# A change to a kernel

A Trainium2 kernel in raw Bass for eight cores. Each change is traced through the code before it is run; then its result is given, and at the end why.

## The inputs

From the reference program:

~~~python
kernel_name = 'mk_audio_tower_d1_tok_audfeat512_r4_d1e34b'
~~~

The reference program's inputs, by name, type and shape, before any split over the cores:

~~~text
x: float32 [32, 256, 23]
L0_tok_W: float32 [128, 115]
L0_tok_b: float32 [128]
L0_tok_gamma: float32 [128]
L0_tok_beta: float32 [128]
L0_attn_W_dq: float32 [128, 64]
L0_attn_W_uq: float32 [64, 128]
L0_attn_W_qr: float32 [64, 16]
L0_attn_W_dkv: float32 [128, 85]
L0_attn_W_ukv: float32 [85, 256]
L0_attn_W_kr: float32 [128, 16]
L0_attn_W_o: float32 [128, 128]
L0_attn_q_ln_g: float32 [64]
L0_attn_q_ln_b: float32 [64]
L0_attn_kv_ln_g: float32 [85]
L0_attn_kv_ln_b: float32 [85]
L0_ffn_gw1: float32 [128, 64]
L0_ffn_gb1: float32 [64]
L0_ffn_gw2: float32 [64, 8]
L0_ffn_gb2: float32 [8]
L0_ffn_we1: float32 [8, 128, 256]
L0_ffn_be1: float32 [8, 256]
L0_ffn_we2: float32 [8, 256, 128]
L0_ffn_be2: float32 [8, 128]
~~~

## The kernel

This version passes the check below. Parts that the changes do not touch are left out, as marked.

~~~python
from contextlib import ExitStack
import numpy as np
import concourse.bass as bass
from concourse import mybir
F32 = mybir.dt.float32
F32R = mybir.dt.float32r
BF16 = mybir.dt.bfloat16
ALU = mybir.AluOpType
ACT = mybir.ActivationFunctionType
AX = mybir.AxisListType
CORES = 8
B_ALL, T_IN, D_IN = 32, 256, 23
B = B_ALL // CORES
CTX = 5
T = T_IN - (CTX - 1)
TILE = T // 2
K_IN = CTX * D_IN
K_PAD = 120
D = 128
N_TOK = B * T
CH = 2 * T
N_CH = N_TOK // CH
CONV_CH = B_ALL * T // CH
CT = CH // TILE
HEADS, DH, R = 8, 16, 2
DQ = DH + R
Q_PROJ, KV_PROJ = D // 2, 2 * D // 3
ROT = HEADS * R
EXPERTS, HID = 8, 256
EPS = 1e-5
SCALE = float(1.0 / np.sqrt(np.float32(DQ)))
STACK = 3 * DQ
SLOT = 64
PROJ_W = 3 * D + 4 * ROT
STAT_W = D + Q_PROJ + KV_PROJ + 1
FRAME_PARTS = (1, 1, 2, 3, 3, 3, 3)
RING = 3
FOLD = 10
W_PIECES = 8
UNITS = N_CH * EXPERTS
ACTS = 8
WIDE = 256
GROUPS = ((0, 1), (1, B))
WARM = (8, 5, 8, 3, 8, 11, 6, 8, 8, 4)
PREPARED = 10
PACK = (("wdq", D, Q_PROJ), ("wdkv", D, KV_PROJ + 1), ("wkr", D, 2 * ROT), ("wo_t", D, D), ("eye", 128, 128),
        ("centre", D, D), ("wq_raw", Q_PROJ, D + 2 * ROT), ("wk_raw", KV_PROJ, 2 * D), ("q_gb", Q_PROJ, 2),
        ("kv_gb", KV_PROJ, 2))
FFN_PACK = (("be1", D, 2 * EXPERTS), ("be2", D, EXPERTS), ("gw1", D, 64), ("gb1", 64, 1), ("gw2", 65, EXPERTS))
TOKEN_PACK = (("trig", TILE, 2 * 4 * ROT), ("rank", TILE, EXPERTS))
R_EXP, R_DIFF, R_END = 2, 13, 24
def width(pack):
    return sum(cols for _, _, cols in pack)
def columns(tile, pack):
    views, at = {}, 0
    for name, rows, cols in pack:
        views[name] = tile[0:rows, at:at + cols]
        at += cols
    return views
def wait(eng, sem, value):
    if value > 0:
        eng.wait_ge(sem, value)
def build(nc, A, out):
    ctx = ExitStack()
    with ctx:
        def sb(name, shape, dt=F32, where=ctx):
            return where.enter_context(nc.sbuf_tensor(name, shape, dt))
        def sem(name):
            return ctx.enter_context(nc.semaphore(name))
# ... lines 70 to 74 left out
        masks = sb("masks", [TILE, 5, TILE], BF16)
        bkv_wide = sb("bkv_wide", [KV_PROJ, TILE])
        idle = sb("idle", [128, 512], BF16)
        pick = sb("pick", [D, EXPERTS, D], F32R)
        be2_two = sb("be2_two", [D, D])
        be2_hi = sb("be2_hi", [D, D], F32R)
        be2_lo = sb("be2_lo", [D, D], F32R)
        vecs = sb("vecs", [D, 16])
        bn = sb("bn", [D, CONV_CH, 6])
        bn_mv = sb("bn_mv", [D, 2])
# ... lines 85 to 91 left out
        cell = sb("cell", [128, 2])
        held = sb("held", [1, 2])
        eye_r = sb("eye_r", [TILE, TILE], F32R)
# ... lines 95 to 110 left out
        xl = sb("xl", [D, N_TOK], F32R)
        rt = [sb(f"rt{i}", [TILE, CT, EXPERTS]) for i in range(6)]
        rs = sb("rs", [TILE, 6, CT])
        cat = sb("cat", [TILE, CT, D], F32R)
        comb_t = [sb(f"comb_t{c}", [D, CH], F32R) for c in range(N_CH)]
        st2 = sb("st2", [TILE, 4, CT])
        xn = sb("xn", [TILE, CT, D])
        gh = sb("gh", [65, CH])
        total = [sb(f"total{i}", [D, CH]) for i in range(N_CH)]
        x_tok = [sb(f"x_tok{i}", [TILE, 2, 2, HEADS, DQ]) for i in range(2)]
        rope = [sb(f"rope{i}", [TILE, 2, 2, 2, ROT]) for i in range(2)]
        stack_mem = [sb(f"stack{i}", [128, 8 * T + WIDE - T], F32R) for i in range(3)]
        stack = [x[:, 0:8 * T].rearrange("p (s j t) -> p s j t", s=2, j=4) for x in stack_mem]
        neg_max = [sb(f"neg_max{i}", [TILE, 2, 2, 4]) for i in range(2)]
        neg_max_t = [sb(f"neg_max_t{i}", [HEADS, T], F32R) for i in range(2)]
        sq2 = sb("sq2", [TILE, CT, D])
        wk_g = sb("wk_g", [KV_PROJ, 2 * D])
        with ExitStack() as raw_mem:
            w1_raw = sb("w1_raw", [D, EXPERTS * HID], where=raw_mem)
            pick_raw = sb("pick_raw", [2 * EXPERTS, EXPERTS, D], where=raw_mem)
            ones = sb("ones", [128, TILE], where=raw_mem)
            bq_wide = sb("bq_wide", [Q_PROJ, TILE], where=raw_mem)
            yq_t = sb("yq_t", [Q_PROJ, D], where=raw_mem)
            yk_t = sb("yk_t", [KV_PROJ, D], where=raw_mem)
            wq_g = sb("wq_g", [Q_PROJ, D + 2 * ROT], where=raw_mem)
        act_f = [sb(f"act_f{i}", [D, 2, CH]) for i in range(4)]
        with ExitStack() as conv_mem:
            def cb(name, shape, dt=F32):
                return sb(name, shape, dt, conv_mem)
# ... lines 140 to 151 left out
        o_rec = sb("o_rec", [TILE, 16, 1])
        o_tok = sb("o_tok", [TILE, 2, D])
        o_feat = sb("o_feat", [D, T])
        W, F, K = columns(pack, PACK), columns(ffn_pack, FFN_PACK), columns(token_pack, TOKEN_PACK)
        wdq, wdkv, wkr, wo_t, eye, centre = (W[n] for n in ("wdq", "wdkv", "wkr", "wo_t", "eye", "centre"))
        wq_raw, wk_raw, q_gb, kv_gb = (W[n] for n in ("wq_raw", "wk_raw", "q_gb", "kv_gb"))
        be1, be2, gw1, gb1, gw2 = (F[n] for n in ("be1", "be2", "gw1", "gb1", "gw2"))
# ... lines 159 to 162 left out
        ps = ctx.enter_context(nc.psum_tensor("ps", [128, 8, 512], F32))
        def bank(k, rows, cols, at=0):
            return ps[0:rows, k, at:at + cols]
        def spread_bank(n):
            return BC + (n % 2 if n > EXPERTS else 0)
        TR = 0
        Y = (0, 4, 0, 0)
        S, P, M0, M1 = 2, 4, 6, 7
        G = (0, 1)
        BC, UP = 0, 2
        def score_bank(b, k):
            return TR if (b, k) == (B - 1, 1) else S
        def score_t_bank(b, k):
            return S if (b, k) in ((B - 2, 2), (B - 1, 1)) else P
        DOWN = (6, 7)
        OUT = ((M0, 0), (M0, 0), (M1, 256), (M1, 256))
        (s_conv_in, s_pack, s_token, s_masks, s_ffn_in, s_pick, s_raw1, s_raw2, s_pool_c, s_idle, s_rowsum, s_wide, s_prepared, s_prep, s_fold, s_fold_hi,
         s_fold_lo, s_conv, s_relu, s_bn, s_normed, s_normed1, s_hs_hi, s_hs_lo, s_hs_lo1, s_stat, s_square, s_proj,
         s_scaled, s_x, s_pool, s_rope, s_slot_hi, s_slot_lo, s_tr, s_tr_act, s_tr_dve, s_score, s_max, s_mt, s_mt_out,
         s_m_dma0, s_m_dma1, s_st, s_exp, s_masked, s_v, s_pv, s_o_out, s_ot, s_rec, s_o_norm, s_nt, s_nt_out, s_wo,
         s_resid, s_cen, s_sq2, s_chain2, s_var2, s_pow, s_root, s_varis, s_xn, s_xt, s_xh, s_xl, s_gate, s_gh, s_logit, s_router, s_rexp,
         s_ct, s_ct_out, s_bc, s_up, s_gelu, s_down, s_weighed, s_total, s_out0, s_out1, s_wsplit,
         s_gsplit, s_picked, s_be2, s_cell, s_blank) = (sem(n) for n in (
            "s_conv_in s_pack s_token s_masks s_ffn_in s_pick s_raw1 s_raw2 s_pool_c s_idle s_rowsum s_wide s_prepared s_prep s_fold s_fold_hi "
            "s_fold_lo s_conv s_relu s_bn s_normed s_normed1 s_hs_hi s_hs_lo s_hs_lo1 s_stat s_square s_proj "
            "s_scaled s_x s_pool s_rope s_slot_hi s_slot_lo s_tr s_tr_act s_tr_dve s_score s_max s_mt s_mt_out "
            "s_m_dma0 s_m_dma1 s_st s_exp s_masked s_v s_pv s_o_out s_ot s_rec s_o_norm s_nt s_nt_out s_wo "
            "s_resid s_cen s_sq2 s_chain2 s_var2 s_pow s_root s_varis s_xn s_xt s_xh s_xl s_gate s_gh s_logit s_router s_rexp "
            "s_ct s_ct_out s_bc s_up s_gelu s_down s_weighed s_total s_out0 s_out1 s_wsplit "
            "s_gsplit s_picked s_be2 s_cell s_blank").split())
        s_frames = [sem(f"s_frames{k}") for k in range(len(FRAME_PARTS))]
        s_m_dma, s_out = (s_m_dma0, s_m_dma1), (s_out0, s_out1)
        def relu_out(c):
            return relu_own[:, c * CH:c * CH + CH] if c < N_CH else relu_other[c % RING][:, :]
        def group_tiles(g):
            return slice(2 * GROUPS[g][0], 2 * GROUPS[g][1])
        def group(x, g):
            return x[:, GROUPS[g][0] * T:GROUPS[g][1] * T]
        def chunk(x, c):
            return x[:, c * CH:c * CH + CH]
        block = ctx.enter_context(nc.Block())
        @block.sync
        def _(sp):
            at = 0
            for n, s_part_in in zip(FRAME_PARTS, s_frames):
                cols = slice(at * CH, (at + n) * CH)
                sp.dma_start(frames[:, cols], A["frames"][:, cols]).then_inc(s_part_in, 16)
                at += n
            sp.dma_start(pick_raw[:, :, :], A["pick"]).then_inc(s_pick, 16)
            sp.dma_start(token_pack[:, :], A["token_pack"]).then_inc(s_token, 16)
            sp.dma_start(masks[:, :, :], A["masks"]).then_inc(s_masks, 16)
            sp.dma_start(w1_raw[:, :], A["we1"]).then_inc(s_raw1, 16)
            sp.dma_start(w2[:, :], A["we2"]).then_inc(s_raw2, 16)
            sp.dma_start(ffn_pack[:, :], A["ffn_pack"]).then_inc(s_ffn_in, 16)
            for b in range(B):
                p = b % 2
                sp.wait_ge(s_mt_out, b + 1)
                for half in range(2):
                    row = SLOT * half + STACK
                    sp.dma_start(stack[b % 3][row:row + 1, 0, :, :].bitcast(F32),
                                 neg_max_t[p][4 * half:4 * half + 4, :].bitcast(F32)).then_inc(s_m_dma[p], 16)
            for c in range(N_CH):
                halves = 1 + c // (N_CH - 1)
                for k in range(halves):
                    cols = slice(k * CH // halves, (k + 1) * CH // halves)
                    sp.wait_ge(s_total, 1 + c + k)
                    sp.dma_start(chunk(out, c)[:, cols], total[c][:, cols]).then_inc(s_out[c], 16)
            for c in range(N_CH):
                sp.wait_ge(s_out[c], 16 * (1 + c // (N_CH - 1)))
        @block.gpsimd
        def _(pool):
            pool.memset(held[:, :], 0.0)
            pool.memset(cell[:, 0:1], 0.0).then_inc(s_cell, 1)
            pool.memset(cell[:, 1:2], 1.0).then_inc(s_cell, 1)
            pool.memset(ones[:, :], 1.0).then_inc(s_pool_c, 1)
            pool.wait_ge(s_pool_c, 1)
            pool.memset(gh[64:65, :], 1.0).then_inc(s_pool_c, 1)
            pool.wait_ge(s_pool_c, 2)
            pool.memset(half4[:, :], -0.5).then_inc(s_pool_c, 1)
            pool.wait_ge(s_cell, 2)
            pool.wait_ge(s_pool_c, 3)
            for b in range(2):
                for side in range(2):
# ... lines 246 to 252 left out
                def step(ins):
                    nonlocal done
                    done += 1
                    ins.then_inc(s_prepared, 1)
                    pool.wait_ge(s_prepared, done)
# ... lines 258 to 270 left out
            def split_weights(k):
                if k == 0:
                    pool.wait_ge(s_raw1, 16)
                n = EXPERTS * HID // W_PIECES
                cols = slice(k * n, k * n + n)
                pool.tensor_copy(w1_hi[:, cols], w1_raw[:, cols]).then_inc(s_wsplit, 1)
                pool.wait_ge(s_wsplit, 2 * k + 1)
                pool.tensor_tensor(w1_lo[:, cols], w1_raw[:, cols], w1_hi[:, cols].bitcast(F32), ALU.subtract)\
                    .then_inc(s_wsplit, 1)
            def rotate(b):
                q = b % 2
                pool.wait_ge(s_scaled, 2 * b + 2)
                ra = rope[q][:, :, :, :, :].rearrange("p t s a r -> p (t s a r)")
                pool.tensor_tensor(ra, ra, trig, ALU.mult).then_inc(s_pool, 1)
                pool.wait_ge(s_pool, b + 1)
                rr = rope[q][:, :, :, :, :].rearrange("p t s a (h r) -> p (t s) a h r", r=R)
                pool.tensor_tensor(x_tok[q][:, :, :, :, DH:].rearrange("p t s h r -> p (t s) h r"),
                                   rr[:, :, 0], rr[:, :, 1], ALU.add).then_inc(s_rope, 1)
            def causal(b, parts):
                p = b % 2
                for k in parts:
                    units, t = ((2, p1[p][:, :, :, :]), (4, p0[p][:, 0:2, :, 0:TILE]), (6, p0[p][:, 2:4, :, 0:TILE]))[k]
                    wait(pool, s_masked, 3 * b + k)
                    pool.wait_ge(s_exp, 6 * b + units)
                    pool.tensor_tensor(held[:, 0:1], held[:, 1:2], held[:, 1:2], ALU.mult)
                    v = t.rearrange("p a b q -> p (a b) q")
                    pool.affine_select(out=v, in_=v, compare_op=ALU.is_ge, fill=0.0, base=0,
                                       pattern=[[0, v.shape[1]], [1, TILE]], channel_multiplier=-1)\
                        .then_inc(s_masked, 1)
            def gate_power(c):
                pool.wait_ge(s_var2, c + 1)
                pool.tensor_tensor(st2[:, 1, :], st2[:, 3, :], half4[:, :], ALU.pow).then_inc(s_pow, 1)
# ... lines 303 to 311 left out
            split_weights(2)
            pool.wait_ge(s_token, 16)
            rotate(0)
            for k in range(3, 6):
                split_weights(k)
            rotate(1)
            for k in range(6, W_PIECES):
                split_weights(k)
            pool.wait_ge(s_ffn_in, 16)
            pool.tensor_copy(gw1_hi[:, :], gw1).then_inc(s_gsplit, 1)
            pool.wait_ge(s_gsplit, 1)
            pool.tensor_tensor(gw1_lo[:, :], gw1, gw1_hi[:, :].bitcast(F32), ALU.subtract).then_inc(s_gsplit, 1)
            pool.memset(be2_two[:, 2 * EXPERTS:], 0.0)
            pool.tensor_copy(be2_two[:, 0:2 * EXPERTS].rearrange("p (a e) -> p a e", a=2),
                             be2.rearrange("p (a e) -> p a e", a=1).to_broadcast([D, 2, EXPERTS])).then_inc(s_be2, 1)
            for i in range(1, B):
                if i >= 2:
                    causal(i - 2, (2,))
# ... lines 330 to 337 left out
        def _(act):
            act.dma_start(conv_in[:, :], A["conv_in"]).then_inc(s_conv_in, 16)
            act.dma_start(pack[:, :], A["pack"]).then_inc(s_pack, 16)
            act.wait_ge(s_cell, 2)
            act.activation(warm[:, 0:1], cell[0:TILE, 1:2], ACT.Sqrt)
            act.wait_ge(s_conv_in, 16)
            for c in range(CONV_CH):
                act.wait_ge(s_conv, c + 1)
# ... lines 346 to 365 left out
            def square(g):
                act.wait_ge(s_stat, g + 1)
                tiles = group_tiles(g)
                act.activation(squares[:, tiles, :], ps[0:TILE, tiles, 0:STAT_W], ACT.Square).then_inc(s_square, 1)
            def token_root(g):
                act.wait_ge(s_varis, g + 1)
                tiles = group_tiles(g)
                act.activation(sums[:, :, tiles], varis[:, :, tiles], ACT.Sqrt).then_inc(s_root, 1)
            def slots_high(b):
                x, sl = x_tok[b % 2], slots[b % 2]
                act.wait_ge(s_rope, b + 1)
                act.wait_ge(s_x, 4 * (b + 1))
                wait(act, s_tr, 4 * (b - 1))
                if b == 0:
                    act.wait_ge(s_pool_c, 3 + 4 + B)
                act.activation(sl[:, :, :, :, 0:DQ].rearrange("p t s h d -> p (t s h) d"),
                               x[:, :, :, :, :].rearrange("p t s h d -> p (t s h) d"), ACT.Identity)\
                    .then_inc(s_slot_hi, 1)
                for side in range(2):
                    at = DQ * (1 + side)
                    act.activation(sl[:, :, side, :, at:at + DQ], x[:, :, side, :, :], ACT.Identity)\
                        .then_inc(s_slot_hi, 1)
            def move_stack(b, k):
                act.wait_ge(s_tr, 4 * b + 2 * k + 1)
                wait(act, s_st, 6 * (b - 2))
                act.activation(stack[b % 3][:, 1 - k, :, 0:TILE],
                               bank(TR, 2 * SLOT, 4 * TILE).rearrange("p (a b) -> p a b", a=4), ACT.Identity)\
                    .then_inc(s_tr_act, 1)
            def max_out(b):
                act.wait_ge(s_mt, b + 1)
                wait(act, s_m_dma[b % 2], 32 * (b // 2))
                act.activation(neg_max_t[b % 2][:, :], bank(S, HEADS, T), ACT.Identity).then_inc(s_mt_out, 1)
            def exp(b, u):
                half, k = u % 2, u // 2
                act.wait_ge(s_st, 6 * b + u + 1)
                if u == 0:
                    wait(act, s_pv, b - 1)
                dst = p1[b % 2][:, :, half, :] if k == 0 else p0[b % 2][:, 2 * k - 2:2 * k, half, :]
                src = bank(score_t_bank(b, k) + half, TILE, 4 * TILE if k == 0 else 2 * WIDE)\
                    .rearrange("p (a b) -> p a b", a=4 if k == 0 else 2)[:, :, 0:TILE if k == 0 else T]
                act.activation(dst, src, ACT.Exp, scale=SCALE).then_inc(s_exp, 1)
            def values_out(b):
                act.wait_ge(s_pv, b + 1)
                wait(act, s_ot, b)
                act.activation(o_sb[:, :, :], bank(M0, D, 2 * T).rearrange("p (a b) -> p a b", a=2), ACT.Identity)\
                    .then_inc(s_o_out, 1)
            def feat_out(b):
                act.wait_ge(s_nt, b + 1)
                wait(act, s_wo, b)
                act.activation(o_feat[:, :], bank(M1, D, T), ACT.Identity).then_inc(s_nt_out, 1)
            def gate_square(c):
                act.wait_ge(s_cen, c + 1)
                act.activation(sq2[:, :, :], bank(G[c], TILE, 4 * D).rearrange("p (a b) -> p a b", a=4), ACT.Square,
                               scale=float(D ** -0.5)).then_inc(s_sq2, 1)
            def gate_high(c):
                act.wait_ge(s_xt, c + 1)
                act.activation(chunk(xh, c), bank(G[c], D, CH), ACT.Identity).then_inc(s_xh, 1)
            def gate_relu(c):
                act.wait_ge(s_gate, c + 1)
                wait(act, s_logit, c)
                act.activation(gh[0:64, :], bank(G[c], 64, CH), ACT.Relu, bias=gb1).then_inc(s_gh, 1)
            def router_exp(c):
                act.wait_ge(s_router, R_END * c + R_EXP)
                act.activation(rt[0][:, :, :], rt[1][:, :, :], ACT.Exp).then_inc(s_rexp, 1)
            def router_tanh(c):
                act.wait_ge(s_router, R_END * c + R_DIFF)
                act.activation(rs[:, 4, :], rs[:, 3, :], ACT.Tanh, scale=0.5).then_inc(s_rexp, 1)
            def combine_out(c):
                act.wait_ge(s_ct, c + 1)
                act.activation(comb_t[c][:, :], bank(G[c], D, CH), ACT.Identity).then_inc(s_ct_out, 1)
            square(0)
            token_root(0)
            slots_high(0)
            square(1)
            move_stack(0, 0)
            move_stack(0, 1)
            token_root(1)
            act.activation(warm[:, 1:2], cell[0:TILE, 0:1], ACT.Exp)
            act.wait_ge(s_pick, 16)
            act.wait_ge(s_blank, 1)
            for i in range(B - 1):
                slots_high(i + 1)
                if i >= 2:
                    values_out(i - 2)
                if i == 0:
                    act.activation(pick[0:2 * EXPERTS, :, :], pick_raw[:, :, :], ACT.Identity).then_inc(s_picked, 1)
                if i >= 1:
                    exp(i - 1, 0)
                    exp(i - 1, 1)
# ... lines 455 to 488 left out
            def gelu(n):
                e, p = n % EXPERTS, n % ACTS
                wait(act, s_down, n - ACTS + 1)
                for half in range(2):
                    act.wait_ge(s_up, 2 * n + half + 1)
                    act.activation(act_f[p][:, half, :], bank(UP + 2 * (n % 2) + half, D, CH), ACT.Gelu,
                                   bias=be1[:, 2 * e + half:2 * e + half + 1]).then_inc(s_gelu, 1)
# ... lines 496 to 518 left out
        def _(dve):
            V = nc.vector
            count = {}
            def link(ins, s=s_prep):
                count[s] = count.get(s, 0) + 1
                ins.then_inc(s, 1)
                dve.wait_ge(s, count[s])
            def newton(v, r, w, s):
                link(V.tensor_tensor(w, r, r, ALU.mult), s)
                link(V.scalar_tensor_tensor(w, w, -0.5, v, op0=ALU.mult, op1=ALU.mult), s)
                link(V.scalar_tensor_tensor(r, w, 1.5, r, op0=ALU.add, op1=ALU.mult), s)
            V.memset(idle[:, :], 0.0).then_inc(s_idle, 1)
            dve.wait_ge(s_cell, 1)
            blank = cell[:, 0:1].rearrange("p (a b) -> p a b", a=1)
            V.tensor_copy(pick[:, :, :], blank.to_broadcast([D, EXPERTS, D])).then_inc(s_blank, 1)
            V.tensor_copy(cat[:, :, 2 * EXPERTS:], blank[0:TILE].to_broadcast([TILE, CT, D - 2 * EXPERTS]))\
                .then_inc(s_blank, 1)
            dve.wait_ge(s_cell, 1)
            for x in stack_mem:
                V.tensor_copy(x[:, 8 * T:], cell[:, 0:1].to_broadcast([128, WIDE - T])).then_inc(s_blank, 1)
            dve.wait_ge(s_pack, 16)
            V.tensor_reduce(vecs[:, 11:12], wdq, AX.X, ALU.add).then_inc(s_rowsum, 1)
            V.tensor_reduce(vecs[:, 13:14], wdkv[:, 0:KV_PROJ], AX.X, ALU.add).then_inc(s_rowsum, 1)
            for c in range(CONV_CH):
                dve.wait_ge(s_relu, c + 1)
                V.bn_stats(bn[:, c, :], relu_out(c)).then_inc(s_bn, 1)
                if c == FOLD + 1:
                    dve.wait_ge(s_fold, 1)
                    V.tensor_copy(yq_t[:, :], bank(6, Q_PROJ, D)).then_inc(s_fold_lo, 1)
                    V.tensor_copy(yk_t[:, :], bank(6, KV_PROJ, D, D)).then_inc(s_fold_lo, 1)
                if c == FOLD + 2:
                    V.tensor_copy(eye_r[:, :], eye[0:TILE, 0:TILE]).then_inc(s_fold_lo, 1)
            dve.wait_ge(s_bn, CONV_CH)
            link(V.bn_aggr(bn_mv[:, :], bn[:, :, :].rearrange("p a b -> p (a b)")))
            mean, var = bn_mv[:, 0:1], bn_mv[:, 1:2]
            v, r, w, gr, neg = (vecs[:, k:k + 1] for k in (3, 4, 5, 6, 7))
            V.tensor_scalar(v, var, EPS, None, ALU.add).then_inc(s_bn, 1)
            V.tensor_scalar(neg, mean, -1.0, None, ALU.mult).then_inc(s_prep, 1)
            count[s_prep] += 1
# ... lines 558 to 569 left out
            def token_sums(g):
                dve.wait_ge(s_square, g + 1)
                tiles = group_tiles(g)
                for k, (at, n) in enumerate(((0, D), (D, Q_PROJ), (D + Q_PROJ, KV_PROJ))):
                    V.tensor_reduce(sums[:, k, tiles], squares[:, tiles, at:at + n], AX.X, ALU.add).then_inc(s_prep, 1)
                count[s_prep] += 3
# ... lines 576 to 585 left out
            def token_rstd(g):
                dve.wait_ge(s_varis, g + 1)
                dve.wait_ge(s_root, g + 2)
                tiles = group_tiles(g)
                link(V.reciprocal(rstd[:, :, tiles], sums[:, :, tiles]))
                newton(varis[:, :, tiles], rstd[:, :, tiles], rwork[:, :, tiles], s_prep)
# ... lines 592 to 598 left out
                def per_token(k, shape):
                    return rstd[:, k, t0:t0 + 2].rearrange("p (t a) -> p t a", a=1).to_broadcast(shape)
# ... lines 601 to 618 left out
            def slots_low(b):
                dve.wait_ge(s_slot_hi, 3 * b + 1)
                for side in range(2):
                    at = DQ * (2 - side)
                    V.tensor_tensor(slots[b % 2][:, :, side, :, at:at + DQ], x_tok[b % 2][:, :, side, :, :],
                                    slots[b % 2][:, :, side, :, 0:DQ].bitcast(F32), ALU.subtract).then_inc(s_slot_lo, 1)
            def move_stack(b, k):
                dve.wait_ge(s_tr, 4 * b + 2 * k + 2)
                wait(dve, s_st, 6 * (b - 2))
                V.tensor_copy(stack[b % 3][:, 1 - k, :, TILE:],
                              bank(TR + 1, 2 * SLOT, 4 * TILE).rearrange("p (a b) -> p a b", a=4)).then_inc(s_tr_dve, 1)
            def neg_maximum(b, u):
                half, k = u % 2, u // 2
                dve.wait_ge(s_score, 6 * b + u + 1)
                if u == 0:
                    wait(dve, s_mt, b - 1)
                dst = neg_max[b % 2][:, 0, half, :] if k == 0 else neg_max[b % 2][:, 1, half, 2 * k - 2:2 * k]
                src = bank(score_bank(b, k) + half, TILE, 4 * TILE if k == 0 else 2 * WIDE)\
                    .rearrange("p (a b) -> p a b", a=4 if k == 0 else 2)[:, :, 0:TILE if k == 0 else T]
                V.tensor_reduce(dst, src, AX.X, ALU.max, negate=True).then_inc(s_max, 1)
            def normalise(b):
                dve.wait_ge(s_ot, b + 1)
                wait(dve, s_nt, b)
                o = bank(M1, TILE, 512).rearrange("p (a c) -> p a c", c=32)
                V.reciprocal(o_rec[:, :, :], o[:, :, DH:DH + 1]).then_inc(s_rec, 1)
                dve.wait_ge(s_rec, b + 1)
                V.tensor_tensor(o_tok[:, :, :].rearrange("p t (a d) -> p (t a) d", d=DH), o[:, :, 0:DH],
                                o_rec[:, :, :].to_broadcast([TILE, 16, DH]), ALU.mult).then_inc(s_o_norm, 1)
            def residual(b):
                dve.wait_ge(s_wo, b + 1)
                hb = h[:, b * T:(b + 1) * T]
                V.scalar_tensor_tensor(hb, bank(OUT[b][0], D, T, OUT[b][1]), o_bias[:, :], hb, op0=ALU.add, op1=ALU.add)\
                    .then_inc(s_resid, 1)
            def gate_var(c):
                dve.wait_ge(s_sq2, c + 1)
                V.tensor_reduce(st2[:, 0, :], sq2[:, :, :], AX.X, ALU.add).then_inc(s_chain2, 1)
                dve.wait_ge(s_chain2, 4 * c + 1)
                V.tensor_scalar(st2[:, 3, :], st2[:, 0, :], EPS, None, ALU.add).then_inc(s_var2, 1)
            def gate_rstd(c):
                r, w, v = (st2[:, k, :] for k in (1, 2, 3))
                dve.wait_ge(s_pow, c + 1)
                V.tensor_tensor(w, r, r, ALU.mult).then_inc(s_chain2, 1)
                dve.wait_ge(s_chain2, 4 * c + 2)
                V.scalar_tensor_tensor(w, w, -0.5, v, op0=ALU.mult, op1=ALU.mult).then_inc(s_chain2, 1)
                dve.wait_ge(s_chain2, 4 * c + 3)
                V.scalar_tensor_tensor(r, w, 1.5, r, op0=ALU.add, op1=ALU.mult).then_inc(s_chain2, 1)
            def gate_norm(c):
                dve.wait_ge(s_chain2, 4 * c + 4)
                wait(dve, s_xt, c)
                V.tensor_tensor(xn[:, :, :], bank(G[c], TILE, 4 * D).rearrange("p (a b) -> p a b", a=4),
                                st2[:, 1, :].rearrange("p (a b) -> p a b", b=1).to_broadcast([TILE, CT, D]),
                                ALU.mult).then_inc(s_xn, 1)
            def gate_low(c):
                dve.wait_ge(s_xh, c + 1)
                V.tensor_tensor(chunk(xl, c), bank(G[c], D, CH), chunk(xh, c).bitcast(F32), ALU.subtract)\
                    .then_inc(s_xl, 1)
            def router(c, ops):
# ... lines 676 to 680 left out
                def over(v):
                    return v.rearrange("p (t a) -> p t a", a=1).to_broadcast(shape)
                def first_largest(k, v, top, sel, tmp):
                    if k == 1:
                        return V.tensor_tensor(sel, v, over(top), ALU.is_equal)
                    if k == 2:
                        return V.tensor_tensor(sel, sel, ranks, ALU.mult)
                    if k == 3:
                        return V.tensor_reduce(tmp, sel, AX.X, ALU.max)
                    return V.tensor_tensor(sel, sel, over(tmp), ALU.is_equal)
                for k in ops:
# ... lines 692 to 724 left out
                    elif k == 20:
                        op = V.tensor_tensor(t[1], t[5], over(r[2]), ALU.mult)
                    elif k == 21:
                        op = V.tensor_tensor(t[2], t[0], t[1], ALU.add)
                    elif k == 22:
                        wait(dve, s_ct, c)
                        op = V.tensor_copy(cat[:, :, 0:EXPERTS], t[2])
                    elif k == 23:
                        op = V.tensor_tensor(cat[:, :, EXPERTS:2 * EXPERTS], t[2], cat[:, :, 0:EXPERTS].bitcast(F32), ALU.subtract)
                    op.then_inc(s_router, 1)
            V.tensor_scalar(group(h, 0), group(relu_own, 0), vecs[:, 8:9], vecs[:, 9:10], ALU.mult, ALU.add)\
                .then_inc(s_normed, 1)
            dve.wait_ge(s_normed, 1)
            dve.wait_ge(s_hs_hi, 1)
            V.tensor_tensor(group(hs_lo, 0), group(h, 0), group(hs_hi, 0).bitcast(F32), ALU.subtract)\
                .then_inc(s_hs_lo, 1)
            dve.wait_ge(s_fold_hi, 2)
            dve.wait_ge(s_fold, 4)
            V.tensor_tensor(proj_lo[:, :], bank(5, D, PROJ_W), proj_hi[:, :].bitcast(F32), ALU.subtract)\
                .then_inc(s_fold_lo, 1)
# ... lines 745 to 756 left out
            for i in range(B - 1):
# ... lines 758 to 762 left out
                neg_maximum(i, 3)
                if i == 1:
                    dve.wait_ge(s_fold, 5)
                    V.tensor_copy(be2_hi[:, :], bank(M0, D, D, 304)).then_inc(s_be2, 1)
                    dve.wait_ge(s_be2, 2)
                    V.tensor_tensor(be2_lo[:, :], bank(M0, D, D, 304), be2_hi[:, :].bitcast(F32), ALU.subtract)\
                        .then_inc(s_be2, 1)
                    V.tensor_copy(o_bias[:, :], bank(M0, D, 1, 300)).then_inc(s_fold_lo, 1)
                    dve.wait_ge(s_fold_lo, 8)
                move_stack(i + 1, 0)
# ... lines 773 to 794 left out
            def weigh(n):
                p = n % ACTS
                dve.wait_ge(s_gelu, 2 * n + 2)
                dve.wait_ge(s_bc, n + 1)
                share = bank(spread_bank(n), D, CH).rearrange("p (a b) -> p a b", a=1).to_broadcast([D, 2, CH])
                V.tensor_tensor(act_f[p][:, :, :], act_f[p][:, :, :], share, ALU.mult).then_inc(s_weighed, 1)
            def finish(c):
                halves = 1 + c // (N_CH - 1)
                dve.wait_ge(s_resid, B)
                dve.wait_ge(s_down, EXPERTS * (c + 1))
                for k in range(halves):
                    cols = slice(k * CH // halves, (k + 1) * CH // halves)
                    V.tensor_tensor(total[c][:, cols], bank(DOWN[c], D, CH)[:, cols], chunk(h, c)[:, cols], ALU.add)\
                        .then_inc(s_total, 1)
            router(0, range(R_EXP, R_END))
            normalise(z)
# ... lines 811 to 830 left out
        def _(pe):
            mm = nc.tensor.matmul
            def three(dst, w_hi, w_lo, x_hi, x_lo, first=True, last=True):
                mm(dst, w_hi, x_hi, start=first, stop=False)
                mm(dst, w_hi, x_lo, start=False, stop=False)
                return mm(dst, w_lo, x_hi, start=False, stop=last)
# ... lines 837 to 852 left out
            def keep_warm(n, k):
                for _ in range(n):
                    mm(bank(k, 128, 512), idle[:, 0:128], idle[:, :], start=True, stop=True)
# ... lines 856 to 870 left out
            def stat(g):
                pe.wait_ge((s_hs_lo, s_hs_lo1)[g], 1)
                pe.wait_ge(s_fold_lo, 4 if g == 0 else 7)
                tiles = group_tiles(g)
                for j in range(tiles.start, tiles.stop):
                    t = slice(j * TILE, (j + 1) * TILE)
                    last = three(bank(j, TILE, STAT_W), hs_hi[:, t], hs_lo[:, t], stat_hi[:, :], stat_lo[:, :])
                last.then_inc(s_stat, 1)
# ... lines 879 to 901 left out
            def wide(b, half, side, m):
                at = (4 * side + m) * T
                return stack_mem[b % 3][SLOT * half:SLOT * half + SLOT, at:at + WIDE]
# ... lines 905 to 957 left out
            def max_t(b):
                pe.wait_ge(s_max, 6 * b + 6)
                for t in range(2):
                    last = nc.tensor.transpose(bank(S, HEADS, TILE, t * TILE),
                                               neg_max[b % 2][:, t, :, :].rearrange("p a b -> p (a b)"),
                                               eye[0:TILE, 0:TILE])
                last.then_inc(s_mt, 1)
# ... lines 965 to 980 left out
            def values_t(b):
                wait(pe, s_resid if b and OUT[b - 1][0] == M1 else s_nt_out, b)
                pe.wait_ge(s_o_out, b + 1)
                for t in range(2):
                    for g in range(2):
                        last = nc.tensor.transpose(bank(M1, TILE, D, (2 * t + g) * D),
                                                   o_sb[:, g, t * TILE:t * TILE + TILE], eye)
                last.then_inc(s_ot, 1)
            def normed_t(b):
                pe.wait_ge(s_o_norm, b + 1)
                for t in range(2):
                    last = nc.tensor.transpose(bank(M1, D, TILE, t * TILE), o_tok[:, t, :], eye[0:TILE, 0:TILE])
                last.then_inc(s_nt, 1)
            def output(b):
                pe.wait_ge(s_nt_out, b + 1)
                mm(bank(OUT[b][0], D, T, OUT[b][1]), wo_t, o_feat[:, :], start=True, stop=True).then_inc(s_wo, 1)
            def gate_centre(c):
                pe.wait_ge(s_resid, 2 * c + 2)
                if c == 0:
                    pe.wait_ge(s_max, 6 * B - 2)
                for j in range(CT):
                    t = slice(c * CH + j * TILE, c * CH + (j + 1) * TILE)
                    last = mm(bank(G[c], TILE, D, j * D), h[:, t], centre, start=True, stop=True)
                last.then_inc(s_cen, 1)
            def gate_t(c):
                pe.wait_ge(s_xn, c + 1)
                for j in range(CT):
                    last = nc.tensor.transpose(bank(G[c], D, TILE, j * TILE), xn[:, j, :], eye[0:TILE, 0:TILE])
                last.then_inc(s_xt, 1)
            def gate(c):
                pe.wait_ge(s_xl, c + 1)
                if c == 0:
                    pe.wait_ge(s_gsplit, 2)
                three(bank(G[c], 64, CH), gw1_hi[:, :], gw1_lo[:, :], chunk(xh, c), chunk(xl, c)).then_inc(s_gate, 1)
            def logits(c):
                pe.wait_ge(s_gh, c + 1)
                for j in range(CT):
                    last = mm(bank(G[c], TILE, EXPERTS, EXPERTS * j), gh[:, j * TILE:j * TILE + TILE], gw2,
                              start=True, stop=True)
                last.then_inc(s_logit, 1)
            def combine_t(c):
                pe.wait_ge(s_router, R_END * (c + 1))
                for j in range(CT):
                    last = mm(bank(G[c], D, TILE, j * TILE), cat[:, j, :], eye_r[:, :], start=True, stop=True)
                last.then_inc(s_ct, 1)
            def up(n):
                c, e = divmod(n, EXPERTS)
                if n < 2:
                    pe.wait_ge(s_exp, 6 * B - 2 + 2 * n)
                    pe.wait_ge(s_wsplit, 2 * W_PIECES)
                for half in range(2):
                    wait(pe, s_gelu, 2 * (n - 2) + half + 1)
                    cols = slice(e * HID + half * D, e * HID + half * D + D)
                    three(bank(UP + 2 * (n % 2) + half, D, CH), w1_hi[:, cols], w1_lo[:, cols],
                          chunk(xh, c), chunk(xl, c)).then_inc(s_up, 1)
            def spread(n):
                c, e = divmod(n, EXPERTS)
                pe.wait_ge(s_ct_out, c + 1)
                if n == 0:
                    pe.wait_ge(s_picked, 1)
                wait(pe, s_weighed, n - 1 if n > EXPERTS else n)
                mm(bank(spread_bank(n), D, CH), pick[:, e, :], comb_t[c][:, :], start=True, stop=True).then_inc(s_bc, 1)
            def bias(c):
                pe.wait_ge(s_be2, 3)
                pe.wait_ge(s_ct_out, c + 1)
                pe.wait_ge(*((s_o_out, B), (s_resid, B))[c])
                mm(bank(DOWN[c], D, CH), be2_hi[:, :], comb_t[c][:, :], start=True, stop=False)
                mm(bank(DOWN[c], D, CH), be2_lo[:, :], comb_t[c][:, :], start=False, stop=False)
            def down(n):
                c, e = divmod(n, EXPERTS)
                pe.wait_ge(s_raw2, 16)
                pe.wait_ge(s_weighed, n + 1)
                for half in range(2):
                    cols = slice(e * HID + half * D, e * HID + half * D + D)
                    last = mm(bank(DOWN[c], D, CH), w2[:, cols], act_f[n % ACTS][:, half, :], start=False,
                              stop=e == EXPERTS - 1 and half == 1)
                last.then_inc(s_down, 1)
            pe.wait_ge(s_relu, CONV_CH)
            stat(0)
# ... lines 1060 to 1136 left out
            combine_t(0)
            normed_t(z)
            up(4)
            spread(0)
            output(z)
            bias(0)
            up(5)
            spread(1)
            gate_centre(1)
            down(0)
            up(6)
            spread(2)
            down(1)
            gate_t(1)
            up(7)
            spread(3)
            gate(1)
            down(2)
            logits(1)
            for n in range(3, UNITS):
                if n + 5 < UNITS:
                    up(n + 5)
                if n == 6:
                    combine_t(1)
                if n + 1 < UNITS:
                    spread(n + 1)
                if n == EXPERTS:
                    bias(1)
                down(n)
def packed(pack, arrays):
    rows = max(r for _, r, _ in pack)
    rows = 128 if rows > TILE else rows
    return np.concatenate([np.pad(arrays[n], ((0, rows - arrays[n].shape[0]), (0, cols - arrays[n].shape[1])))
                           for n, _, cols in pack], 1)
def kernel(**inputs):
# ... lines 1172 to 1211 left out
    aps = {n[3:-5]: nc.dram_tensor(n, v.shape, mybir.dt.from_np(v.dtype), kind="ExternalInput").ap()
           for n, v in per_core[0].items()}
    out = nc.dram_tensor("out_dram", (D, N_TOK), F32, kind="ExternalOutput").ap()
# ... lines 1215 to 1218 left out
~~~

## The check

Each version is built for the chip and then run in the instruction-level simulator with its race detector on. The run must end, and the outputs must be finite and agree with the reference within bounds. A version can fail by a data race, a semaphore race, a deadlock, NaN or inf, wrong values, a read of memory that it has not written, or a refusal by the build. The simulator fills memory that was never written with NaN and refuses most reads of bytes that still belong to an earlier tile. The race detector takes semaphore waits and drains, with what follows from them, as order. Queue order serves between TensorE's matmuls and transposes, except in the row-tile case below; on another engine it does not order a compute instruction's write after an earlier compute instruction's read, whatever the distance. It also counts as data races, when nothing orders them, two engines on one PSUM bank and 32-partition quadrant, reads included; two matmuls from different row tiles of one tiling mode into one bank and quadrant; and two Pool instructions in which different Q7 cores both read or both write the same 16 partitions, the cores being counted from each operand's start partition. A wait on an engine's compute instruction covers its earlier compute instructions. Most reads of SBUF or PSUM bytes last written under another tensor's name are refused, padding included.

## Change 1, to the kernel above

~~~diff
--- before.py
+++ after.py
@@ -48,7 +48,7 @@
         ("kv_gb", KV_PROJ, 2))
 FFN_PACK = (("be1", D, 2 * EXPERTS), ("be2", D, EXPERTS), ("gw1", D, 64), ("gb1", 64, 1), ("gw2", 65, EXPERTS))
 TOKEN_PACK = (("trig", TILE, 2 * 4 * ROT), ("rank", TILE, EXPERTS))
-R_EXP, R_DIFF, R_END = 2, 13, 24
+R_EXP, R_DIFF, R_END = 2, 13, 22
 def width(pack):
     return sum(cols for _, _, cols in pack)
 def columns(tile, pack):
@@ -75,10 +75,8 @@
         masks = sb("masks", [TILE, 5, TILE], BF16)
         bkv_wide = sb("bkv_wide", [KV_PROJ, TILE])
         idle = sb("idle", [128, 512], BF16)
-        pick = sb("pick", [D, EXPERTS, D], F32R)
         be2_two = sb("be2_two", [D, D])
-        be2_hi = sb("be2_hi", [D, D], F32R)
-        be2_lo = sb("be2_lo", [D, D], F32R)
+        be2_rows = sb("be2_rows", [D, D])
         vecs = sb("vecs", [D, 16])
         bn = sb("bn", [D, CONV_CH, 6])
         bn_mv = sb("bn_mv", [D, 2])
@@ -111,15 +109,18 @@
         xl = sb("xl", [D, N_TOK], F32R)
         rt = [sb(f"rt{i}", [TILE, CT, EXPERTS]) for i in range(6)]
         rs = sb("rs", [TILE, 6, CT])
-        cat = sb("cat", [TILE, CT, D], F32R)
-        comb_t = [sb(f"comb_t{c}", [D, CH], F32R) for c in range(N_CH)]
+        comb = sb("comb", [TILE, CT, EXPERTS])
+        comb_t = [sb(f"comb_t{c}", [D, CH]) for c in range(N_CH)]
         st2 = sb("st2", [TILE, 4, CT])
         xn = sb("xn", [TILE, CT, D])
         gh = sb("gh", [65, CH])
         total = [sb(f"total{i}", [D, CH]) for i in range(N_CH)]
         x_tok = [sb(f"x_tok{i}", [TILE, 2, 2, HEADS, DQ]) for i in range(2)]
         rope = [sb(f"rope{i}", [TILE, 2, 2, 2, ROT]) for i in range(2)]
-        stack_mem = [sb(f"stack{i}", [128, 8 * T + WIDE - T], F32R) for i in range(3)]
+        with ExitStack() as pair_mem:
+            stack_mem = [sb(f"stack{i}", [128, 8 * T + WIDE - T], F32R, where=pair_mem) for i in range(2)]
+        share1 = sb("share1", [D, 2 * (8 * T + WIDE - T) + 4])
+        stack_mem.append(sb("stack2", [128, 8 * T + WIDE - T], F32R))
         stack = [x[:, 0:8 * T].rearrange("p (s j t) -> p s j t", s=2, j=4) for x in stack_mem]
         neg_max = [sb(f"neg_max{i}", [TILE, 2, 2, 4]) for i in range(2)]
         neg_max_t = [sb(f"neg_max_t{i}", [HEADS, T], F32R) for i in range(2)]
@@ -127,7 +128,6 @@
         wk_g = sb("wk_g", [KV_PROJ, 2 * D])
         with ExitStack() as raw_mem:
             w1_raw = sb("w1_raw", [D, EXPERTS * HID], where=raw_mem)
-            pick_raw = sb("pick_raw", [2 * EXPERTS, EXPERTS, D], where=raw_mem)
             ones = sb("ones", [128, TILE], where=raw_mem)
             bq_wide = sb("bq_wide", [Q_PROJ, TILE], where=raw_mem)
             yq_t = sb("yq_t", [Q_PROJ, D], where=raw_mem)
@@ -152,6 +152,8 @@
         o_rec = sb("o_rec", [TILE, 16, 1])
         o_tok = sb("o_tok", [TILE, 2, D])
         o_feat = sb("o_feat", [D, T])
+        share0 = sb("share0", [D, EXPERTS * CH])
+        share = [x[:, 0:EXPERTS * CH].rearrange("p (e t) -> p e t", e=EXPERTS) for x in (share0, share1)]
         W, F, K = columns(pack, PACK), columns(ffn_pack, FFN_PACK), columns(token_pack, TOKEN_PACK)
         wdq, wdkv, wkr, wo_t, eye, centre = (W[n] for n in ("wdq", "wdkv", "wkr", "wo_t", "eye", "centre"))
         wq_raw, wk_raw, q_gb, kv_gb = (W[n] for n in ("wq_raw", "wk_raw", "q_gb", "kv_gb"))
@@ -163,34 +165,33 @@
         ps = ctx.enter_context(nc.psum_tensor("ps", [128, 8, 512], F32))
         def bank(k, rows, cols, at=0):
             return ps[0:rows, k, at:at + cols]
-        def spread_bank(n):
-            return BC + (n % 2 if n > EXPERTS else 0)
         TR = 0
         Y = (0, 4, 0, 0)
         S, P, M0, M1 = 2, 4, 6, 7
         G = (0, 1)
-        BC, UP = 0, 2
+        UP = 2
         def score_bank(b, k):
             return TR if (b, k) == (B - 1, 1) else S
         def score_t_bank(b, k):
             return S if (b, k) in ((B - 2, 2), (B - 1, 1)) else P
         DOWN = (6, 7)
         OUT = ((M0, 0), (M0, 0), (M1, 256), (M1, 256))
-        (s_conv_in, s_pack, s_token, s_masks, s_ffn_in, s_pick, s_raw1, s_raw2, s_pool_c, s_idle, s_rowsum, s_wide, s_prepared, s_prep, s_fold, s_fold_hi,
+        (s_conv_in, s_pack, s_token, s_masks, s_ffn_in, s_raw1, s_raw2, s_pool_c, s_idle, s_rowsum, s_wide, s_prepared, s_prep, s_fold, s_fold_hi,
          s_fold_lo, s_conv, s_relu, s_bn, s_normed, s_normed1, s_hs_hi, s_hs_lo, s_hs_lo1, s_stat, s_square, s_proj,
          s_scaled, s_x, s_pool, s_rope, s_slot_hi, s_slot_lo, s_tr, s_tr_act, s_tr_dve, s_score, s_max, s_mt, s_mt_out,
          s_m_dma0, s_m_dma1, s_st, s_exp, s_masked, s_v, s_pv, s_o_out, s_ot, s_rec, s_o_norm, s_nt, s_nt_out, s_wo,
          s_resid, s_cen, s_sq2, s_chain2, s_var2, s_pow, s_root, s_varis, s_xn, s_xt, s_xh, s_xl, s_gate, s_gh, s_logit, s_router, s_rexp,
-         s_ct, s_ct_out, s_bc, s_up, s_gelu, s_down, s_weighed, s_total, s_out0, s_out1, s_wsplit,
-         s_gsplit, s_picked, s_be2, s_cell, s_blank) = (sem(n) for n in (
-            "s_conv_in s_pack s_token s_masks s_ffn_in s_pick s_raw1 s_raw2 s_pool_c s_idle s_rowsum s_wide s_prepared s_prep s_fold s_fold_hi "
+         s_ct, s_ct_out, s_up, s_gelu, s_down, s_weighed, s_total, s_out0, s_out1, s_wsplit,
+         s_gsplit, s_be2, s_cell, s_blank) = (sem(n) for n in (
+            "s_conv_in s_pack s_token s_masks s_ffn_in s_raw1 s_raw2 s_pool_c s_idle s_rowsum s_wide s_prepared s_prep s_fold s_fold_hi "
             "s_fold_lo s_conv s_relu s_bn s_normed s_normed1 s_hs_hi s_hs_lo s_hs_lo1 s_stat s_square s_proj "
             "s_scaled s_x s_pool s_rope s_slot_hi s_slot_lo s_tr s_tr_act s_tr_dve s_score s_max s_mt s_mt_out "
             "s_m_dma0 s_m_dma1 s_st s_exp s_masked s_v s_pv s_o_out s_ot s_rec s_o_norm s_nt s_nt_out s_wo "
             "s_resid s_cen s_sq2 s_chain2 s_var2 s_pow s_root s_varis s_xn s_xt s_xh s_xl s_gate s_gh s_logit s_router s_rexp "
-            "s_ct s_ct_out s_bc s_up s_gelu s_down s_weighed s_total s_out0 s_out1 s_wsplit "
-            "s_gsplit s_picked s_be2 s_cell s_blank").split())
+            "s_ct s_ct_out s_up s_gelu s_down s_weighed s_total s_out0 s_out1 s_wsplit "
+            "s_gsplit s_be2 s_cell s_blank").split())
         s_frames = [sem(f"s_frames{k}") for k in range(len(FRAME_PARTS))]
+        s_share = [sem(f"s_share{e}") for e in range(EXPERTS)]
         s_m_dma, s_out = (s_m_dma0, s_m_dma1), (s_out0, s_out1)
         def relu_out(c):
             return relu_own[:, c * CH:c * CH + CH] if c < N_CH else relu_other[c % RING][:, :]
@@ -208,7 +209,6 @@
                 cols = slice(at * CH, (at + n) * CH)
                 sp.dma_start(frames[:, cols], A["frames"][:, cols]).then_inc(s_part_in, 16)
                 at += n
-            sp.dma_start(pick_raw[:, :, :], A["pick"]).then_inc(s_pick, 16)
             sp.dma_start(token_pack[:, :], A["token_pack"]).then_inc(s_token, 16)
             sp.dma_start(masks[:, :, :], A["masks"]).then_inc(s_masks, 16)
             sp.dma_start(w1_raw[:, :], A["we1"]).then_inc(s_raw1, 16)
@@ -221,6 +221,13 @@
                     row = SLOT * half + STACK
                     sp.dma_start(stack[b % 3][row:row + 1, 0, :, :].bitcast(F32),
                                  neg_max_t[p][4 * half:4 * half + 4, :].bitcast(F32)).then_inc(s_m_dma[p], 16)
+            def share_out(c):
+                sp.wait_ge(s_ct_out, c + 1)
+                for e in range(EXPERTS):
+                    row = comb_t[c][e:e + 1, :].rearrange("p (a t) -> p a t", a=1).to_broadcast([1, D, CH])
+                    sp.dma_start(share[c][:, e, :], row).then_inc(s_share[e], 16)
+            for c in range(N_CH):
+                share_out(c)
             for c in range(N_CH):
                 halves = 1 + c // (N_CH - 1)
                 for k in range(halves):
@@ -321,9 +328,8 @@
             pool.tensor_copy(gw1_hi[:, :], gw1).then_inc(s_gsplit, 1)
             pool.wait_ge(s_gsplit, 1)
             pool.tensor_tensor(gw1_lo[:, :], gw1, gw1_hi[:, :].bitcast(F32), ALU.subtract).then_inc(s_gsplit, 1)
-            pool.memset(be2_two[:, 2 * EXPERTS:], 0.0)
-            pool.tensor_copy(be2_two[:, 0:2 * EXPERTS].rearrange("p (a e) -> p a e", a=2),
-                             be2.rearrange("p (a e) -> p a e", a=1).to_broadcast([D, 2, EXPERTS])).then_inc(s_be2, 1)
+            pool.memset(be2_two[:, EXPERTS:], 0.0)
+            pool.tensor_copy(be2_two[:, 0:EXPERTS], be2).then_inc(s_be2, 1)
             for i in range(1, B):
                 if i >= 2:
                     causal(i - 2, (2,))
@@ -432,7 +438,8 @@
                 act.activation(rs[:, 4, :], rs[:, 3, :], ACT.Tanh, scale=0.5).then_inc(s_rexp, 1)
             def combine_out(c):
                 act.wait_ge(s_ct, c + 1)
-                act.activation(comb_t[c][:, :], bank(G[c], D, CH), ACT.Identity).then_inc(s_ct_out, 1)
+                act.wait_ge(s_blank, c + 1)
+                act.activation(comb_t[c][0:EXPERTS, :], bank(G[c], EXPERTS, CH), ACT.Identity).then_inc(s_ct_out, 1)
             square(0)
             token_root(0)
             slots_high(0)
@@ -441,14 +448,10 @@
             move_stack(0, 1)
             token_root(1)
             act.activation(warm[:, 1:2], cell[0:TILE, 0:1], ACT.Exp)
-            act.wait_ge(s_pick, 16)
-            act.wait_ge(s_blank, 1)
             for i in range(B - 1):
                 slots_high(i + 1)
                 if i >= 2:
                     values_out(i - 2)
-                if i == 0:
-                    act.activation(pick[0:2 * EXPERTS, :, :], pick_raw[:, :, :], ACT.Identity).then_inc(s_picked, 1)
                 if i >= 1:
                     exp(i - 1, 0)
                     exp(i - 1, 1)
@@ -529,11 +532,8 @@
                 link(V.scalar_tensor_tensor(r, w, 1.5, r, op0=ALU.add, op1=ALU.mult), s)
             V.memset(idle[:, :], 0.0).then_inc(s_idle, 1)
             dve.wait_ge(s_cell, 1)
-            blank = cell[:, 0:1].rearrange("p (a b) -> p a b", a=1)
-            V.tensor_copy(pick[:, :, :], blank.to_broadcast([D, EXPERTS, D])).then_inc(s_blank, 1)
-            V.tensor_copy(cat[:, :, 2 * EXPERTS:], blank[0:TILE].to_broadcast([TILE, CT, D - 2 * EXPERTS]))\
-                .then_inc(s_blank, 1)
-            dve.wait_ge(s_cell, 1)
+            for c in range(N_CH):
+                V.memset(comb_t[c][:, :], 0.0).then_inc(s_blank, 1)
             for x in stack_mem:
                 V.tensor_copy(x[:, 8 * T:], cell[:, 0:1].to_broadcast([128, WIDE - T])).then_inc(s_blank, 1)
             dve.wait_ge(s_pack, 16)
@@ -725,12 +725,8 @@
                     elif k == 20:
                         op = V.tensor_tensor(t[1], t[5], over(r[2]), ALU.mult)
                     elif k == 21:
-                        op = V.tensor_tensor(t[2], t[0], t[1], ALU.add)
-                    elif k == 22:
                         wait(dve, s_ct, c)
-                        op = V.tensor_copy(cat[:, :, 0:EXPERTS], t[2])
-                    elif k == 23:
-                        op = V.tensor_tensor(cat[:, :, EXPERTS:2 * EXPERTS], t[2], cat[:, :, 0:EXPERTS].bitcast(F32), ALU.subtract)
+                        op = V.tensor_tensor(comb[:, :, :], t[0], t[1], ALU.add)
                     op.then_inc(s_router, 1)
             V.tensor_scalar(group(h, 0), group(relu_own, 0), vecs[:, 8:9], vecs[:, 9:10], ALU.mult, ALU.add)\
                 .then_inc(s_normed, 1)
@@ -763,10 +759,8 @@
                 neg_maximum(i, 3)
                 if i == 1:
                     dve.wait_ge(s_fold, 5)
-                    V.tensor_copy(be2_hi[:, :], bank(M0, D, D, 304)).then_inc(s_be2, 1)
+                    V.tensor_copy(be2_rows[:, :], bank(M0, D, D, 304)).then_inc(s_be2, 1)
                     dve.wait_ge(s_be2, 2)
-                    V.tensor_tensor(be2_lo[:, :], bank(M0, D, D, 304), be2_hi[:, :].bitcast(F32), ALU.subtract)\
-                        .then_inc(s_be2, 1)
                     V.tensor_copy(o_bias[:, :], bank(M0, D, 1, 300)).then_inc(s_fold_lo, 1)
                     dve.wait_ge(s_fold_lo, 8)
                 move_stack(i + 1, 0)
@@ -795,9 +789,10 @@
             def weigh(n):
                 p = n % ACTS
                 dve.wait_ge(s_gelu, 2 * n + 2)
-                dve.wait_ge(s_bc, n + 1)
-                share = bank(spread_bank(n), D, CH).rearrange("p (a b) -> p a b", a=1).to_broadcast([D, 2, CH])
-                V.tensor_tensor(act_f[p][:, :, :], act_f[p][:, :, :], share, ALU.mult).then_inc(s_weighed, 1)
+                c, e = divmod(n, EXPERTS)
+                dve.wait_ge(s_share[e], 16 * (c + 1))
+                both = share[c][:, e, :].rearrange("p (a b) -> p a b", a=1).to_broadcast([D, 2, CH])
+                V.tensor_tensor(act_f[p][:, :, :], act_f[p][:, :, :], both, ALU.mult).then_inc(s_weighed, 1)
             def finish(c):
                 halves = 1 + c // (N_CH - 1)
                 dve.wait_ge(s_resid, B)
@@ -1021,7 +1016,7 @@
             def combine_t(c):
                 pe.wait_ge(s_router, R_END * (c + 1))
                 for j in range(CT):
-                    last = mm(bank(G[c], D, TILE, j * TILE), cat[:, j, :], eye_r[:, :], start=True, stop=True)
+                    last = nc.tensor.transpose(bank(G[c], EXPERTS, TILE, j * TILE), comb[:, j, :], eye[0:TILE, 0:TILE])
                 last.then_inc(s_ct, 1)
             def up(n):
                 c, e = divmod(n, EXPERTS)
@@ -1033,19 +1028,11 @@
                     cols = slice(e * HID + half * D, e * HID + half * D + D)
                     three(bank(UP + 2 * (n % 2) + half, D, CH), w1_hi[:, cols], w1_lo[:, cols],
                           chunk(xh, c), chunk(xl, c)).then_inc(s_up, 1)
-            def spread(n):
-                c, e = divmod(n, EXPERTS)
-                pe.wait_ge(s_ct_out, c + 1)
-                if n == 0:
-                    pe.wait_ge(s_picked, 1)
-                wait(pe, s_weighed, n - 1 if n > EXPERTS else n)
-                mm(bank(spread_bank(n), D, CH), pick[:, e, :], comb_t[c][:, :], start=True, stop=True).then_inc(s_bc, 1)
             def bias(c):
-                pe.wait_ge(s_be2, 3)
+                pe.wait_ge(s_be2, 2)
                 pe.wait_ge(s_ct_out, c + 1)
                 pe.wait_ge(*((s_o_out, B), (s_resid, B))[c])
-                mm(bank(DOWN[c], D, CH), be2_hi[:, :], comb_t[c][:, :], start=True, stop=False)
-                mm(bank(DOWN[c], D, CH), be2_lo[:, :], comb_t[c][:, :], start=False, stop=False)
+                mm(bank(DOWN[c], D, CH), be2_rows[:, :], comb_t[c][:, :], start=True, stop=False)
             def down(n):
                 c, e = divmod(n, EXPERTS)
                 pe.wait_ge(s_raw2, 16)
@@ -1137,19 +1124,15 @@
             combine_t(0)
             normed_t(z)
             up(4)
-            spread(0)
             output(z)
             bias(0)
             up(5)
-            spread(1)
             gate_centre(1)
+            up(6)
             down(0)
-            up(6)
-            spread(2)
+            gate_t(1)
             down(1)
-            gate_t(1)
             up(7)
-            spread(3)
             gate(1)
             down(2)
             logits(1)
@@ -1158,8 +1141,6 @@
                     up(n + 5)
                 if n == 6:
                     combine_t(1)
-                if n + 1 < UNITS:
-                    spread(n + 1)
                 if n == EXPERTS:
                     bias(1)
                 down(n)
~~~

### Trace

1. Hunks in order.
- `R_END` goes from 24 to 22.
- `pick`, `be2_hi` and `be2_lo` leave, and `be2_rows` (F32) arrives.
- `cat` becomes `comb` [126, 4, 8], and `comb_t` becomes F32.
- stack0 and stack1 are scoped in `pair_mem`, and `share1` is allocated over them.
- `pick_raw` leaves `raw_mem`, and `share0` is added.
- `spread_bank`, `BC`, `s_pick`, `s_picked` and `s_bc` leave, and `s_share[0..7]` arrive.
- SP drops the pick load and gains `share_out(0)` and `share_out(1)`.
- Pool writes be2 once into `be2_two`.
- ACT `combine_out` writes 8 rows and waits on `s_blank`. The pick copy and its waits leave.
- DVE memsets `comb_t`, ends the router at k = 21, keeps one be2 copy, and `weigh` reads `share`.
- PE transposes `comb`, loses `spread`, has one bias matmul, and moves up(6) and gate_t(1).

2. Sizes. T = 252, TILE = 126, CH = 504, N_CH = 2. Each stack is 8*252 + 4 = 2020 floats, 8080 bytes. `share1` is 4044 floats, 16176 bytes. Does it cover both stacks? With padding to 32 bytes each stack takes 8096 and the pair 16192. 16176 also pads to 16192, so stack2 starts past stack1's end. The view uses 8*504 = 4032 floats, which is in range. `share0` needs 16128 bytes. Removals give back 4096 + 512 + 1920 bytes, and the conv scope lines are left out, so the total cannot be formed.

3. `share1` overlays stack[0] (b = 0, 3) and stack[1] (b = 1). Its writer waits `s_ct_out` 2, which follows `combine_t(1)` on PE at n == 6, after every attention matmul in PE's program. A wait on that instruction covers earlier PE reads. The stack copies by ACT and DVE and the row DMAs fed those reads. The widest stack read ends at 7*252 + 256 = 2020, inside its own tensor. Nothing reads the stacks later. Closed by `sp.wait_ge(s_ct_out, c + 1)`.

4. `raw_mem` shrinks by 4096 bytes, so `ones`, `bq_wide`, `yq_t` and others move down under act_f[2]. act_f0..3 take 16128 bytes, so the layout after them is unchanged. Can a gelu overwrite them while Pool still reads? `up(0)` waits `s_wsplit` 16, the last split, which covers Pool's preparation. PE and DVE uses are in the fold, before the router. This closes.

5. `s_blank`. Before: pick 1, cat 2, stacks 3 to 5. Now: comb_t[0] 1, comb_t[1] 2, stacks 3 to 5. The total is still 5, so an unseen wait for 5 means the same. `combine_out(c)` waits c + 1, the memset of its own tensor. The stack copies still have `dve.wait_ge(s_cell, 1)` before them, and cell column 0 is the first `s_cell` increment.

6. Bias. `be2_two` has be2 in columns 0..7 and zeros in 8..127. The transpose itself is in left-out PE lines, but its bank region 304..431 is unchanged. `be2_rows` then has eight be2 rows and zeros below. `s_be2` is 1 from Pool and 2 from DVE, so both the self-wait and the wait in `bias` for 2 are reachable. `comb_t` rows 8..127 are memset to 0, so no NaN enters the K = 128 product. Both operands are F32.

7. Router. Steps 0..21 make 22 increments, matching `R_END`: `combine_t` waits 22 and 44, and exp waits 22c + 2. k == 21 writes `comb` after `wait(dve, s_ct, c)`, which guards PE's earlier read. The waits in front of each step are in left-out router lines. The transpose takes [126, 8] F32 with a [126, 126] eye to [8, 126] in bank G[c], the same form as `max_t`. Four of them fill 504 columns, and ACT reads 8 rows by 504.

8. PE order. Can up(6) before down(0) lock? It needs gelu(4), which needs up(4) and no `s_down`, since 4 - 8 + 1 is negative. The first gelu needing down is gelu(8). gate_t(1) before down(1) needs `s_xn` 2. DVE work before that can depend on weigh up to 2, whose ups are issued, and on shares for chunk 0, which SP sends without any PE down. No cycle is visible.

9. The new DMA. The source is one row with shape [1, 128, 504], the middle step 0, which repeats a source and does not step partitions. The destination is [128, 504]. Element counts agree. The passing row DMA likewise pairs [1, 4, 252] with [4, 252]. Both slowest non-1 dims are 128, so 16 engines serve it (the Trainium skill, DMA: Bandwidth & Descriptors). share0 e = 0: SP waits `s_ct_out` 1, the DMA gives `s_share[0]` 16, and `weigh(0)` waits 16. That read is covered if no other increment can arrive first.

10. Can another increment arrive? Each `s_share[e]` receives 16 from `share_out(0)` and 16 from `share_out(1)`. SP waits only `s_ct_out` 1 and 2 and never waits on a share DMA. So `share_out(1)` for e must be ordered after `weigh(e)`'s wait by some route through `s_ct_out` 2.
- e = 0..5: PE runs down(5), with `pe.wait_ge(s_weighed, 6)`, at loop n = 5, before combine_t(1) at n = 6. weigh(0) to weigh(5) have passed their waits. Ordered.
- e = 7: PE at n = 6 issues up(11), combine_t(1), down(6). up(11) waits gelu(9), which itself needs only down(2). combine_t(1) waits `s_router` 44. Does the router end after weigh(7) on DVE?

11. The DVE tail is left out but unchanged, and the passing version fixes this order. There weigh(7) waited `s_bc` 8, from spread(7). spread(7) was issued at n = 6 after combine_t(1), which waited for every router step of c = 1. Had weigh(7) stood before the router's end on DVE, that version would have deadlocked. So router(1) ends before weigh(7) in DVE's program, and `s_router` 44 does not cover weigh(7).

12. Does ACT supply the order instead? combine_out(1) would need ahead of it a gelu whose up PE issues after down(7), and the first of these is gelu(13). In the passing code spread(8) at n = 7 waits `s_ct_out` 2 before up(13) at n = 8, so combine_out(1) precedes gelu(13). `s_blank` adds nothing. No route exists.

13. Result for e = 7: the wait `s_share[7]` >= 16 in weigh(7) is unordered with the second DMA's increments, and the two DMAs are not ordered by completion. The Trainium skill, DMA: Bandwidth & Descriptors, states that completion is not FIFO per issuing engine, and that two DMAs in flight on one semaphore let partial counts fill a wait. Sixteen can therefore be reached partly by chunk 1's increments while share0's slice 7 is unfinished. In time, chunk 0's DMA is probably long done, so values would look right, but nothing orders it. e = 6 depends on the unseen DVE order.

14. Remaining: weigh(8..15) wait 32, the full sum, so those are sound. Banks 0 and 1 lose the spread traffic, and DOWN guards stay.

15. Ranking: the certain fault is the reuse of `s_share[7]` across chunks, present on every schedule as a missing order. The unformed space total is only a possibility. The forecast is a semaphore race on `s_share`.

Verdict before the run: it fails with a semaphore race (chance of passing: 12 in 100).

### Result

The version failed with a semaphore race.

~~~text
SemaphoreRace: SP (I-92) increments semaphore 198:s_share6 from 16 to 32 and is not ordered after DVE (I-956)'s wait for it >= 16, which can be met by SP (I-83) (incremented it to 16) and also by this update: on hardware the wait may pass after either.
~~~

## Trying a fix

Steps 10 to 13 found this fault. I-83 and I-92 are the chunk 0 and chunk 1 DMAs on `s_share6`, and I-956 is `weigh(6)`'s wait for 16. Step 10 left e = 6 open, and it races like e = 7. SP must wait for `weigh(e)` before reusing its semaphore.

~~~diff
--- before.py
+++ after.py
@@ -225,4 +225,5 @@
                 sp.wait_ge(s_ct_out, c + 1)
                 for e in range(EXPERTS):
+                    wait(sp, s_weighed, EXPERTS * (c - 1) + e + 1)
                     row = comb_t[c][e:e + 1, :].rearrange("p (a t) -> p a t", a=1).to_broadcast([1, D, CH])
                     sp.dma_start(share[c][:, e, :], row).then_inc(s_share[e], 16)
~~~

For chunk 0 the count is at most 0, so no wait is issued. For chunk 1 it is e + 1, and the increment of `s_weighed` by `weigh(e)` follows its share wait, so all eight reuses are ordered. `weigh(0)` to `weigh(7)` need only chunk 0 shares and gelus, so no cycle is expected, though the DVE tail is left out. No semaphore or byte is added. A second fault hidden behind the race remains the main risk. Chance of passing: 82 in 100.

The patched version passed the check.

The pass confirms that chunk 1's share DMAs are now ordered after the waits of `weigh(0)` to `weigh(7)`; the patched version was not run on a chip. It cures the fault. It gives up sending a chunk 1 share before its chunk 0 unit is weighed, and for e = 0 to 5 the wait was not needed. "SP must wait for `weigh(e)`" is too strong: a separate semaphore for each chunk and expert would also do.

## Why change 1 failed

An increment that a wait for at least a count did not count is safe when it is ordered after that wait, or after the increments that the wait counted. `sp.wait_ge(s_ct_out, c + 1)` gave slots 6 and 7 neither. Before the change there was no share DMA: PE's `spread` raised `s_bc` once per unit, and PE's increments follow one another.

A chip could be harmed. The Trainium skill's DMA page says that completion is not FIFO per issuing engine, and that two DMAs in flight on one semaphore can fill a wait with partial counts, leaving stale data. That overlap is possible but unlikely in time.

The trace in hindsight. Step 13 worked out e = 7 and left e = 6 to "the unseen DVE order". The printed lines already went further: `pe.wait_ge(s_weighed, n + 1)` for unit 6 stands in `down(6)`, after `combine_t(1)`, so PE supplied no order there either. Step 11's argument for unit 7 does not carry over to unit 6, because `spread(6)` was issued at n = 5, before `combine_t(1)`. That DVE supplies none for unit 6 rests on the message, since the order of `weigh(6)` and the router's last steps is left out. Step 10 has a slip: `gelu(9)` waits `s_down` 2, which `down(1)` raises, not `down(2)`; the conclusion there is unchanged. Steps 8 and 11 both leaned on left-out DVE lines. Recounted, these hold: 22 router steps, 2020 floats per stack, 16192 padded bytes for the pair and for `share1`, and 5 `s_blank` increments. The pass of the patched version settles the doubts about space, bias, `comb_t` and the overlays for the check.

To carry over. When a change makes DMAs of successive chunks share a semaphore, follow for each slot, up to the last, how the later chunk's DMA is ordered after the earlier chunk's wait or after that chunk's DMA; a slot with no such path needs its own semaphore, a wait before its reuse, or an earlier chunk's wait that takes the full sum.
